# A change to a kernel

A Trainium2 kernel in raw Bass. Each change is traced through the code before it is run; then its result is given, and at the end why.

## The inputs

The reference program's inputs, by name, type and shape:

~~~text
x: float32 [8, 256, 256]
ctx_1024: float32 [8, 120, 256]
mask_1x1xSxS2_ik0: int32 [1, 1, 256, 120]
L0_xattn_w_q: float32 [256, 256]
L0_xattn_w_k: float32 [256, 256]
L0_xattn_w_v: float32 [256, 256]
L0_xattn_w_o: float32 [256, 256]
L0_ffn_gate_w: float32 [256, 64]
L0_ffn_shared_gate_w: float32 [256, 1]
L0_ffn_shared_gate_up_w: float32 [256, 1024]
L0_ffn_shared_down_w: float32 [512, 256]
L0_ffn_expert_gate_up_w: float32 [64, 256, 256]
L0_ffn_expert_down_w: float32 [64, 128, 256]
L1_xattn_W_q: float32 [256, 256]
L1_xattn_b_q: float32 [256]
L1_xattn_W_k: float32 [256, 256]
L1_xattn_b_k: float32 [256]
L1_xattn_W_v: float32 [256, 256]
L1_xattn_b_v: float32 [256]
L1_xattn_W_o: float32 [256, 256]
L1_xattn_b_o: float32 [256]
L1_ffn_gate_weight: float32 [32, 256]
L1_ffn_gate_bias: float32 [32]
L1_ffn_w_gate: float32 [32, 256, 128]
L1_ffn_w_up: float32 [32, 256, 128]
L1_ffn_w_down: float32 [32, 128, 256]
L1_ffn_shared_w_gate: float32 [256, 128]
L1_ffn_shared_w_up: float32 [256, 128]
L1_ffn_shared_w_down: float32 [128, 256]
L1_ffn_anchor_w_gate: float32 [16, 256, 64]
L1_ffn_anchor_w_up: float32 [16, 256, 64]
L1_ffn_anchor_w_down: float32 [16, 64, 256]
~~~

## The kernel

This version passes the check below. Parts that the changes do not touch are left out, as marked.

~~~python
import numpy as np
import concourse.bass as bass
from concourse import mybir
from contextlib import ExitStack
F32 = mybir.dt.float32
I32 = mybir.dt.int32
U32 = mybir.dt.uint32
ALU = mybir.AluOpType
ACT = mybir.ActivationFunctionType
AX = mybir.AxisListType
P = 128
D = 256
NT = 16
NB = 8
SK = 120
H = 16
ROW = 280
E0 = 64
CAP = 128
R1 = 32
NA = 16
E1 = R1 + NA
T1 = 127
TA = 31
K0 = 8
K1 = 7
Q = 4
NEW = 22
EARLY, BESIDE = 1, 3
FRONT, HELD = 4, 18
NBX = 7
NYT = 6
BIG = 65536.0
SEG = 17
DUM = R1 * SEG
SEG_A = DUM + 1
DUM_A = SEG_A + NA * SEG
BIG1 = 131072.0
OFF = 30000.0
NEG = -3.0e38
EPS = 1e-5
NTL = T1 + TA
AHEAD, EVERY = 48, 4
NU = 2 * NT
LEAD = 7
NR = 33856
def constants():
# ... lines 48 to 51 left out
    parts = [
        ("ident", (p == j)),
        ("upper", (p < j)),
        ("ones", np.ones((P, P))),
# ... lines 56 to 73 left out
def tile_order():
    order, anchors = list(range(AHEAD)), list(range(T1, NTL))
    for i in range(AHEAD, T1):
        order.append(i)
        if (i + 1 - AHEAD) % EVERY == 0:
            order.append(anchors.pop(0))
    return order + anchors
ORDER = tile_order()
ROUTED = ORDER.index(T1 - 1) + 1
FIRST_A = ORDER.index(T1)
def beside(i, late):
    i -= late
    m = i + FRONT if i < 0 else FRONT + i // 3
    if (i >= 0 and i % 3) or not 0 <= m < 12 * (BESIDE - EARLY):
        return None, 0
    g, m = EARLY + m // 12, m % 12
    return (("gate", "up")[m % 2], 4 * g + m // 2) if m < 8 else ("down", 4 * g + m - 8)
class Once:
    def __init__(self, engine, sems):
        self.engine, self.sems, self.had = engine, sems, {}
    def wait_ge(self, name, n):
        if n > self.had.get(name, 0):
            self.engine.wait_ge(self.sems[name], n)
            self.had[name] = n
class Chain:
    def __init__(self, sem):
        self.sem, self.n = sem, 0
    def up(self):
        self.n += 1
        return self.sem, 1
WNAMES = ["wq0", "wk0", "wv0", "wo0", "wq1", "wk1", "wv1", "wo1"]
SIGNALS = (
# ... lines 106 to 111 left out
    + ["p_z", "p_va", "p_set", "p_y", "p_xc"]
    + ["s_kt", "s_tr", "s_q", "s_v", "s_s", "s_t", "s_o", "s_wo", "s_h2t", "s_rt", "s_ps"]
    + ["s_gu", "s_dn", "s_ta", "s_g", "s_t2", "s_y", "s_tot", "s_tab"]
    + ["a_own", "a_kt", "a_ln", "a_ht", "a_q", "a_ex", "a_pt", "a_rc", "a_ln2", "a_h2t", "a_d", "a_sig", "a_ew", "a_sco"]
    + ["a_ss", "a_sl", "a_at", "a_yt"]
    + ["dv", "d_ln", "d_h", "d_v", "d_cap", "d_mx", "d_pt", "d_cx", "d_x", "d_ln2", "d_hr", "d_lg", "d_sn", "d_sel", "d_ps"]
    + ["d_sum", "d_ri", "d_as", "d_add", "d_xt", "d_wc", "d_di", "d_ac", "d_kt", "d_bq", "d_xc", "d_tot", "d_pad", "d_cnt"]
    + ["d_tab", "d_xf", "d_out"]
)
def build(nc, a, out):
    place = constants()[1]
    ncst = sum(n for _, n in place.values())
    buf0 = nc.dram_tensor("buf0", [E0 * P, ROW], F32)
    buf1 = nc.dram_tensor("buf1", [(DUM_A + 1) * P, ROW], F32)
    yb0 = nc.dram_tensor("yb0", [(2048 + P) * Q, D], F32)
    yb1 = nc.dram_tensor("yb1", [(2048 + P) * Q, D], F32)
    yba = nc.dram_tensor("yba", [2048, D], F32)
    x_d = a["x"].rearrange("b s d -> (b s) d").rearrange("(n p) d -> p n d", p=P)
    out_d = out.rearrange("b s d -> (b s) d").rearrange("(n p) d -> p n d", p=P)
    with ExitStack() as ctx:
        def sb(name, shape, dt=F32):
            return ctx.enter_context(nc.sbuf_tensor(name, shape, dt))
        PS = ctx.enter_context(nc.psum_tensor("PS", [P, 8, 512], F32))
        C = sb("C", [P, ncst])
        def cst(name):
            o, n = place[name]
            return C[:, o:o + n]
        ident, upper, ones = cst("ident"), cst("upper"), cst("ones")
        X = sb("X", [P, NT, D])
        H2T = sb("H2T", [P, 2, NT * P])
        WS1 = sb("WS1", [P, 768])
        BX = sb("BX", [P, 4, ROW])
        XT = sb("XT", [P, 3, 2, P])
        SL = sb("SL", [P, 2, P])
        AC = sb("AC", [P, 3, P])
        AT = sb("AT", [P, 2, P])
        YT = sb("YT", [P, 3, D])
        DF = sb("DF", [P, 4])
        WC = sb("WC", [P, 8])
        DI = sb("DI", [P, NTL], I32)
        TE = sb("TE", [P, NTL])
        TI = sb("TI", [P, NTL], I32)
        JK = sb("JK", [P, 2, 2, 8])
        SS_ = sb("SS_", [P, 2, 512])
        AS_ = sb("AS_", [P, 4, 512])
        BO = sb("BO", [1, D])
        BQK = sb("BQK", [P, 4])
        GB = sb("GB", [P, R1])
        WR1 = sb("WR1", [P, 2, R1])
        SIG = sb("SIG", [P, NT])
        ST = sb("ST", [P, 4, 2, 6])
        MV = sb("MV", [P, 4, 2, 2])
        NW = sb("NW", [P, 4, 2, 2])
        MX = sb("MX", [P, 3, 8])
        BKM = sb("BKM", [P, 2])
        T2_ = sb("T2_", [P, 4, 64])
        KEY = sb("KEY", [P, 4, 64])
        SUM = sb("SUM", [P, 2, 64])
        M8 = sb("M8", [P, 4, 8])
        G8 = sb("G8", [P, 4, 4, 8])
        GS = sb("GS", [P, 4, 16])
        R8 = sb("R8", [P, 4, 2, 8])
        IX = sb("IX", [P, 4, 8], U32)
# ... lines 175 to 177 left out
        RI = sb("RI", [P, 6, 8], I32)
        K8 = sb("K8", [P, 4, 8])
        Z = sb("Z", [P, ROW])
        TU = sb("TU", [P, NTL], I32)
        PAD = sb("PAD", [P, E1], I32)
        TOT = sb("TOT", [P, E1])
        TIL = sb("TIL", [P, E1])
        CUM = sb("CUM", [P, E1])
        CNT = sb("CNT", [P, 8])
        CMP = sb("CMP", [P, E1])
        CNTG = sb("CNTG", [P, 4, 4])
        R = sb("R", [P, NR])
        at = [0]
        def reg(n):
            at[0] += n
            return R[:, at[0] - n:at[0]]
        CT = reg(1920).rearrange("p (c n) -> p c n", c=2)
        for_l0 = at[0]
        CAPM = reg(2 * SK).rearrange("p (n k) -> p n k", n=2)
        MSK = reg(2 * SK).rearrange("p (n k) -> p n k", n=2).bitcast(I32)
        MF = reg(2 * SK).rearrange("p (n k) -> p n k", n=2)
        LG = reg(256).rearrange("p (s e) -> p s e", s=4)
# ... lines 200 to 202 left out
        YLA = reg(4096)
        KALL = reg(3840).rearrange("p (c b e k) -> p c b e k", c=2, b=NB, e=2)
        AW0R = reg(4 * 512)
        AW0 = AW0R.rearrange("p (w c n) -> p w c n", w=4, c=2)
        YL = [YLA[:, 1024 * i:1024 * i + 1024] for i in range(3)]
        lo = at[0]
        HH = reg(2 * 512).rearrange("p (s n d) -> p s n d", s=2, n=2)
        HT = reg(2 * 512).rearrange("p (s c t) -> p s c t", s=2, c=2)
        QT = reg(2 * 512).rearrange("p (s c t) -> p s c t", s=2, c=2)
        VAR = reg(NB * 512)
        VA = VAR.rearrange("p (b g e n) -> p b g e n", b=NB, g=8, e=2)
        VAQ = VAR.rearrange("p (b g q d) -> p b g q d", b=NB, g=8, q=4)
        SM = reg(3 * 960).rearrange("p (s h k) -> p s h k", s=3, h=8)
        PT = reg(4 * 512).rearrange("p (s h t) -> p s h t", s=4, h=4)
        CXT = reg(2 * 256).rearrange("p (s c t) -> p s c t", s=2, c=2)
        RCT = reg(2 * 256).rearrange("p (s n) -> p s n", s=2)
        HR = reg(6 * ROW).rearrange("p (s n) -> p s n", s=6)
        BV = reg(D)
        RP = reg(256).rearrange("p (s e) -> p s e", s=4)
        SEL = reg(256).rearrange("p (s e) -> p s e", s=4)
        EQ = reg(12 * R1).rearrange("p (s n) -> p s n", s=2)
# ... lines 224 to 232 left out
        EWR = [R[:, o:o + 768] for o in ring_at]
        BXS = [BX[:, i, :] for i in range(4)] + [R[:, NR - ROW * i:NR - ROW * i + ROW] for i in (3, 2, 1)]
        YTS = [YT[:, i, :] for i in range(3)] + [AS_[:, 3, 0:D], AS_[:, 3, D:2 * D], AS_[:, 2, D:2 * D]]
# ... lines 236 to 239 left out
        WA = R[:, 24576:28672].rearrange("p (l n) -> p l n", l=NA)
        WD = R[0:64, 28672:32768].rearrange("p (l n) -> p l n", l=NA)
        YF = R[:, 0:NT * Q * D].rearrange("p (s n) -> p s n", s=NT)
        YA = R[:, 24576:24576 + NT * D].rearrange("p (s n) -> p s n", s=NT)
        CM3 = SG0R[:, 0:E1 * 16].rearrange("p (e j) -> p e j", j=16)
        PADF = SG0R[:, E1 * 16:E1 * 17]
# ... lines 246 to 253 left out
        S = {name: ctx.enter_context(nc.semaphore(name)) for name in SIGNALS}
        def chunks(name):
            return a[name].rearrange("(c p) n -> p c n", p=P)
        def aw(l, i):
            return (AW1 if l else AW0)[:, i, :, :]
        def ps_scores(l, u, half):
            return PS[:, (2 * u + half) % 3 if l else half, :].rearrange("p (h k) -> p h k", k=P)[:, :, 0:SK]
        spot = {}
        def misc(*key):
            return PS[:, spot[key], 0:256]
        def two(ap):
            return ap.rearrange("p (c t) -> p c t", c=2)
        def mm(e, out_, pairs):
            for i, (left, right) in enumerate(pairs):
                m = e.matmul(out_, left, right, start=(i == 0), stop=(i == len(pairs) - 1))
            return m
        def tr2(e, out_, src):
            e.transpose(out_[:, 0:128], src[:, 0:128], ident)
            return e.transpose(out_[:, 128:256], src[:, 128:256], ident)
        def pause(n):
            for _ in range(n):
                yield
        def step(active):
            for g in list(active):
                if next(g, "end") == "end":
                    active.remove(g)
        def result(i):
            j = i - E0
            s = i % NYT if j < 0 else j % NYT
            return s, i // NYT + 1 if j < 0 else (E0 - s + NYT - 1) // NYT + j // NYT + 1
        def all_back(w, i):
            for k in range(i - NYT + 1, i + 1):
                s, n = result(k)
                w.wait_ge(f"yt{s}", 16 * n)
        def width(i):
            return P if ORDER[i] < T1 else 64
        def scattered(w, l, n):
            if l or n >= 0:
                s = n % 6
                w.wait_ge(f"sc{s}", (n // 6 + 1) * 128 if l == 0 else (3 if s < 4 else 2) * 128 + (n // 6 + 1) * 112)
        def waits_x(w, l, n):
            if l == 0:
                w.wait_ge(f"l_x{n // 4}", 16)
            elif n in (0, 2):
                w.wait_ge("d_xc", n // 2 + 1)
            else:
                w.wait_ge("p_xc", 1 if n == 1 else n - 1)
        def sweep(l, main, prepare, finish, first, behind):
            active = [first] if first is not None else []
            for u in range(4 - LEAD, NU + 1):
                if (u + LEAD) % 4 == 0 and (u + LEAD) // 4 < NB:
                    active.append(prepare((u + LEAD) // 4))
                for slot in range(6):
                    main(u, slot)
                    if slot == 4 and u % 2 and 0 <= u - 2:
                        active.append(finish((u - 2) // 2, active))
                    elif u == NU and slot == 5:
                        active.append(finish(NT - 1, active))
                    step(active)
                    if u >= NU - 5 and (slot % 2 or u == NU):
                        step(active)
            active.extend(behind)
            while active:
                step(active)
        block = ctx.enter_context(nc.Block())
        @block.tensor
        def _(e):
            w = Once(e, S)
            def attention(l, behind, ready):
                wq, wk, wv, wo = (aw(l, i) for i in range(4))
                turns = [5, 7]
                reader = {}
                def bank(*key, sem, n):
                    b = turns.pop(0)
                    turns.append(b)
                    if b in reader:
                        w.wait_ge(*reader[b])
                    reader[b] = (sem, n)
                    spot[(l,) + key] = b
                    return PS[:, b, 0:256]
                w.wait_ge(f"l_{WNAMES[4 * l + 1]}", 16)
                w.wait_ge("l_ct", 16)
                if l:
                    w.wait_ge("d_xt", E0)
                    w.wait_ge("d_ac", E0)
                    w.wait_ge("a_yt", E0)
                    w.wait_ge("d_as", 16)
                    w.wait_ge("d_ps", 16)
                    w.wait_ge("d_lg", 16)
                def keys_out(c):
                    for half in range(2):
                        mm(e, PS[:, 2 * c + half, 0:480],
                           [(wk[:, k, c * P:c * P + P], CT[:, k, half * 480:half * 480 + 480]) for k in range(2)]).then_inc(
                               S["s_kt"], 1)
                def values_out(b):
                    w.wait_ge(f"l_{WNAMES[4 * l + 2]}", 16)
                    m = bank("v", b, sem="d_v", n=8 * l + b + 1)
                    mm(e, m[0:SK, :], [(CT[:, k, b * SK:b * SK + SK], wv[:, k, :]) for k in range(2)]).then_inc(S["s_v"], 1)
                def rows_in(b, i):
                    w.wait_ge("l_c", 16)
                    w.wait_ge("d_h", 16 * l + 2 * b + i + 1)
                    tr2(e, bank("ht", 2 * b + i, sem="a_ht", n=16 * l + 2 * b + i + 1), HH[:, b % 2, i, :]).then_inc(S["s_tr"], 1)
                def queries(b, c):
                    w.wait_ge(f"l_{WNAMES[4 * l]}", 16)
                    w.wait_ge("a_ht", 16 * l + 2 * b + 2)
                    m = bank("q", b, c, sem="a_q", n=16 * l + 2 * b + c + 1)
                    mm(e, m, [(wq[:, k, c * P:c * P + P], HT[:, b % 2, k, :]) for k in range(2)]).then_inc(S["s_q"], 1)
                def prepare(b):
                    yield from pause(13)
                    for i in range(2):
                        rows_in(b, i)
                        yield from pause(4)
                    yield from pause(4)
                    for c in range(2):
                        queries(b, c)
                        yield from pause(4)
                    if b + 1 < NB:
                        values_out(b + 1)
                def scores(u):
                    n, b, s = u // 2, u // 4, (u // 4) % 2
                    w.wait_ge("a_q", 16 * l + 2 * b + 2)
                    w.wait_ge("a_kt", 4 * l + 4)
                    w.wait_ge("d_kt", 4 * l + 4)
                    if l == 0:
                        w.wait_ge("d_cap", 2 * u)
                    elif u:
                        w.wait_ge("a_ex", 64 + max(1, 2 * u - 1))
                    for c in range(2):
                        for half in range(2):
                            r = slice(32 * (2 * (u % 2) + half), 32 * (2 * (u % 2) + half) + 32)
                            x = e.matmul(ps_scores(l, u, half)[:, 2 * c:2 * c + 2, :], QT[r, s, c, (n % 2) * P:(n % 2) * P + P],
                                         KALL[r, c, b, :, :], start=True, stop=True)
                            if c:
                                x.then_inc(S["s_s"], 1)
                def turn(u, half):
                    z = u % 3
                    w.wait_ge("a_ex", 64 * l + 2 * u + half + 1)
                    if u:
                        if l == 0:
                            w.wait_ge("a_pt", 2 * (u - 1) + half + 1)
                        elif half == 0:
                            w.wait_ge("a_pt", 64 + u)
                        else:
                            w.wait_ge("d_pt", u)
                    for i in range(4):
                        x = e.transpose(PS[0:SK, 3 + half, i * P:i * P + P], SM[:, z, 4 * half + i, :], ident)
                    x.then_inc(S["s_t"], 1)
                def values(u):
                    n = u // 2
                    b = n // 2
                    if l == 0:
                        w.wait_ge("a_pt", 2 * u + 2)
                    else:
                        w.wait_ge("a_pt", 64 + u + 1)
                        w.wait_ge("d_pt", u + 1)
                    w.wait_ge("d_v", 8 * l + b + 1)
                    if n:
                        w.wait_ge("d_cx", 16 * l + n)
                    for what in range(2):
                        for side in range(2):
                            for half in range(2):
                                r = 2 * (u % 2) + half
                                for c in range(2):
                                    q = (r + 2 * c) % 4
                                    left = VA[0:SK, b, 4 * c + r, side, :] if what == 0 else \
                                        cst("pair")[0:SK, 32 * side:32 * side + 32]
                                    x = e.matmul(PS[32 * q:32 * q + 32, 6, 256 * what + P * c:256 * what + P * c + P], left,
                                                 PT[0:SK, 2 * (u % 2) + half, 2 * c + side, :],
                                                 start=(side == 0), stop=(side == 1))
                    x.then_inc(S["s_o"], 1)
                def finish(n, active):
                    s, k = n % 4, n % 2
                    yield from pause(3)
                    pairs = [(CXT[:, k, c, :], wo[:, c, :]) for c in range(2)]
                    w.wait_ge("d_cx", 16 * l + n + 1)
                    w.wait_ge(f"l_{WNAMES[4 * l + 3]}", 48)
                    if l:
                        w.wait_ge("l_small", 128)
                        pairs.append((ones[0:1, :], BO[0:1, :]))
                    mm(e, bank("wo", n, sem="d_x", n=16 * l + n + 1), pairs).then_inc(S["s_wo"], 1)
                    yield from pause(11)
                    w.wait_ge("d_hr", 16 * l + n + 1)
                    tr2(e, bank("h2t", n, sem="a_h2t", n=16 * l + n + 1), HR[:, n % 6, 0:D]).then_inc(S["s_h2t"], 1)
                    yield from pause(3)
                    w.wait_ge("a_h2t", 16 * l + n + 1)
                    if l == 0:
                        w.wait_ge("l_wr0", 16)
                        m = bank("rt", n, sem="d_lg", n=n + 1)
                        mm(e, m[:, 0:65], [(H2T[:, i, n * P:n * P + P], WR0[:, i, :]) for i in range(2)]).then_inc(S["s_rt"], 1)
                        yield from pause(6)
                    else:
                        w.wait_ge("l_small", 128)
                        m = bank("rt", n, sem="a_sco", n=n + 1)
                        mm(e, m[:, 0:R1], [(H2T[:, i, n * P:n * P + P], WR1[:, i, :]) for i in range(2)]).then_inc(S["s_rt"], 1)
                        yield from pause(14)
                    wd = E1 if l else 64
                    w.wait_ge("d_sel", 16 * l + n + 1)
                    if l:
                        w.wait_ge("d_sum", 17 + n)
                    elif n:
                        w.wait_ge("d_sum", n)
                    else:
                        w.wait_ge("p_set", 1)
                    m = bank("ps", n, sem="d_ps", n=16 * l + n + 1)
                    mm(e, m[:, 0:wd], [(upper, SEL[:, s, 0:wd]), (ones, SUM[:, k, 0:wd])]).then_inc(S["s_ps"], 1)
                    done.add(n)
                    ready.add(n)
                def main(u, slot):
                    v, ahead = u - 1, 0 <= u + 1 < NU
                    if u == NU:
                        if slot == 0:
                            values(u - 2)
                        elif slot == 1:
                            turn(v, 0)
                            turn(v, 1)
                        elif slot == 3:
                            values(v)
                    elif slot == 1 and 0 <= u - 2 < NU:
                        values(u - 2)
                    elif slot == 2 and 0 <= v < NU:
                        turn(v, 0)
                    elif slot == 3:
                        if 0 <= v < NU:
                            turn(v, 1)
                        if ahead and u >= 0:
                            scores(u + 1)
                done = set()
                keys_out(0)
                for i in range(2):
                    rows_in(0, i)
                keys_out(1)
                for c in range(2):
                    queries(0, c)
                scores(0)
                values_out(0)
                values_out(1)
                if l:
                    w.wait_ge("d_add", 16)
                else:
                    turns.append(2)
                    reader[2] = "d_kt", 4
                def tables():
                    while NT - 1 not in done:
                        yield
                    w.wait_ge("d_sum", 33)
                    m = bank("tot", sem="d_tot", n=1)
                    mm(e, m[:, 0:E1], [(ones, SUM[:, 0, 0:E1])]).then_inc(S["s_tot"], 1)
                    yield from pause(10)
                    w.wait_ge("d_cnt", 4)
                    bank("tab", sem="d_tab", n=1)
                    m = PS[:, spot[1, "tab"], :]
                    for o, col in ((0, 3), (NTL, 2)):
                        e.matmul(m[:, o:o + T1], CNT[:, col:col + 1].broadcast_to([P, P]), ident[:, 0:T1], start=True, stop=True)
                        x = e.matmul(m[:, o + T1:o + NTL], CNT[:, col + 4:col + 5].broadcast_to([P, P]), ident[:, 0:TA],
                                     start=True, stop=True)
                    x.then_inc(S["s_tab"], 1)
                sweep(l, main, prepare, finish, None, behind + ([tables()] if l else []))
            def shared(l, nchunk, gate, up, down, ready, groups):
                k = nchunk * groups[0]
                for g in groups:
                    while NT - 1 not in ready:
                        yield
                    rhs = [H2T[:, c, g * 512:g * 512 + 512] for c in range(2)]
                    w.wait_ge("a_h2t", 16 * l + 4 * g + 4)
                    if l == 0:
                        w.wait_ge("l_s0", 32 if g < EARLY else 64)
                        w.wait_ge("d_cap", 64)
                        w.wait_ge("a_pt", 64)
                    else:
                        w.wait_ge("l_small", 128)
                        w.wait_ge("a_ex", 128)
                        w.wait_ge("a_pt", 96)
                        w.wait_ge("d_pt", 32)
                    w.wait_ge("d_cx", 16 * l + 16)
                    z0 = k
                    for i in range(nchunk):
                        ws = k % 2
                        if k == 1:
                            w.wait_ge("d_ps", 16)
                            w.wait_ge("d_lg", 16)
                        if k > 1:
                            w.wait_ge("d_as", 16 * l + k - 1)
                        mm(e, PS[:, 2 * ws, :], [(gate(c, i), rhs[c]) for c in range(2)])
                        mm(e, PS[:, 2 * ws + 1, :], [(up(c, i), rhs[c]) for c in range(2)]).then_inc(S["s_gu"], 1)
                        k += 1
                        yield from pause(6)
                    for j in range(4):
                        n, bk = 4 * g + j, (4, 6)[j % 2]
                        w.wait_ge("d_as", 16 * l + k)
                        if n > 1:
                            w.wait_ge("d_add", 16 * l + n - 1)
                        mm(e, PS[:, bk, 0:256],
                           [(AS_[:, (z0 + i) % 4, j * P:j * P + P], down(i)) for i in range(nchunk)]).then_inc(S["s_dn"], 1)
                        yield from pause(3)
            ready0 = set()
            attention(0, [shared(0, 4, lambda c, i: SG0[:, c, i * P:i * P + P],
                                 lambda c, i: SG0[:, c, 512 + i * P:512 + i * P + P], lambda i: SD0[:, i, :],
                                 ready0, range(EARLY))], ready0)
            def turn_rows(i):
                j = i if i < E0 else i - E0
                w.wait_ge(f"bx{i % NBX}", 16 * (i // NBX + 1))
                if j > 1:
                    w.wait_ge("d_xt", i - 1)
                tr2(e, PS[:, j % 2, 0:256], BXS[i % NBX][:, 0:D]).then_inc(S["s_ta"], 1)
            w.wait_ge("d_as", 4 * EARLY)
            w.wait_ge("d_add", 4 * EARLY)
            w.wait_ge("d_lg", 16)
            w.wait_ge("d_ps", 16)
            def shared_step(what, k):
                if what == "down":
                    g, j = k // 4, k % 4
                    w.wait_ge("d_as", 4 * g + 4)
                    if j > 1:
                        w.wait_ge("d_add", k - 1)
                    mm(e, PS[:, 6 + j % 2, 0:256],
                       [(AS_[:, i, j * P:j * P + P], SD0L[:, i, :]) for i in range(4)]).then_inc(S["s_dn"], 1)
                    return
                g, i = k // 4, k % 4
                rhs = [H2T[:, c, g * 512:g * 512 + 512] for c in range(2)]
                w.wait_ge("l_s0", 64)
                w.wait_ge("d_add", 4 * g)
                if what == "gate":
                    w.wait_ge("a_ss", k)
                    mm(e, PS[:, 6, :], [(SG0L[:, c, i * P:i * P + P], rhs[c]) for c in range(2)])
                else:
                    w.wait_ge("d_as", k)
                    mm(e, PS[:, 7, :], [(SG0L[:, c, 512 + i * P:512 + i * P + P], rhs[c]) for c in range(2)]).then_inc(
                        S["s_gu"], 1)
            w.wait_ge("a_h2t", 16)
            for i in range(-FRONT, E0 + 3):
                if 0 <= i < E0:
# ... lines 585 to 613 left out
            def shared_behind():
                def half(g, weights):
                    w.wait_ge("l_small", 128)
                    w.wait_ge("a_h2t", 16 + 4 * g + 4)
                    w.wait_ge("a_ex", 128)
                    w.wait_ge("a_pt", 96)
                    w.wait_ge("d_pt", 32)
                    if g > 1:
                        w.wait_ge("d_as", 16 + g - 1)
                    return mm(e, PS[:, 2 * (g % 2) + (weights is su1), :],
                              [(weights[:, c, :], H2T[:, c, g * 512:g * 512 + 512]) for c in range(2)])
                def downs(g):
                    w.wait_ge("d_cx", 32)
                    w.wait_ge("d_as", 16 + g + 1)
                    for j in range(4):
                        if g and j % 2 == 0:
                            w.wait_ge("d_add", 16 + 4 * (g - 1) + j + 2)
                        o = 256 * (j % 2)
                        e.matmul(PS[:, (4, 6)[j // 2], o:o + 256], AS_[:, g, j * P:j * P + P], sd1,
                                 start=True, stop=True).then_inc(S["s_dn"], 1)
# ... lines 634 to 659 left out
            w.wait_ge("a_sco", 16)
            w.wait_ge("d_cx", 32)
            regs = {}
            for i in range(NTL + 3):
# ... lines 664 to 681 left out
                if 0 <= i - 2 < NTL:
                    j, wd = i - 2, width(i - 2)
                    w.wait_ge("d_ac", E0 + j + 1)
                    if j > 1:
                        w.wait_ge("a_at", j - 1)
                    e.transpose(PS[0:wd, 6 + j % 2, 0:P], AC[:, j % 2, 0:wd], ident).then_inc(S["s_t2"], 1)
                if 0 <= i - 3 < NTL:
                    j, wd = i - 3, width(i - 3)
# ... lines 690 to 696 left out
        def _(e):
            w = Once(e, S)
            def clears():
                w.wait_ge("p_z", 1)
                b0f = buf0.rearrange("a b -> (a b)").rearrange("(p r n) -> p r n", p=P, n=ROW)
                y0f, y1f = (y.rearrange("a b -> (a b)").rearrange("(p r n) -> p r n", p=P, n=D) for y in (yb0, yb1))
                for r in range(0, 64, 8):
                    e.dma_start(b0f[:, r:r + 8, :], Z[:, :].unsqueeze(1).broadcast_to([P, 8, ROW])).then_inc(S["z_b0"], 16)
                for k in range(17):
                    w.wait_ge("s_s", 2 * k + 2)
                    rs = slice(4 * k, 4 * k + 4)
                    e.dma_start(y0f[:, rs, :], Z[:, 0:D].unsqueeze(1).broadcast_to([P, 4, D])).then_inc(S["z_y0"], 16)
                    e.dma_start(y1f[:, rs, :], Z[:, 0:D].unsqueeze(1).broadcast_to([P, 4, D])).then_inc(S["z_y1"], 16)
            def w_load(i):
                dst, src, sem = (AW1 if i > 3 else AW0)[:, i % 4, :, :], chunks(WNAMES[i]), S["l_" + WNAMES[i]]
                if i % 4 < 3:
                    e.dma_start(dst, src).then_inc(sem, 16)
                else:
                    e.dma_start(dst[:, 0, :], src[:, 0, :]).then_inc(sem, 16)
                    e.dma_start(dst[0:64, 1, :], src[64:P, 1, :]).then_inc(sem, 16)
                    e.dma_start(dst[64:P, 1, :], src[0:64, 1, :]).then_inc(sem, 16)
            def x_load(i):
                e.dma_start(X[:, 4 * i:4 * i + 4, :], x_d[:, 4 * i:4 * i + 4, :]).then_inc(S[f"l_x{i}"], 16)
# ... lines 720 to 738 left out
            def w1_load(g):
                es = slice(4 * g, 4 * g + 4)
                e.dma_start(W1[:, es, :], a["w1"][:, es, :]).then_inc(S[f"w1_{g}"], 16)
            def e0_load(i):
                s = i % NEW
                if 5 <= i < NEW:
                    w.wait_ge("s_s", 64)
                    w.wait_ge("s_o", 32)
                    w.wait_ge("s_wo", 16)
                if i >= NEW:
                    w.wait_ge("s_y", i - NEW + 1)
                e.dma_start(EWR[s], a["ew"][i]).then_inc(S[f"ew{s // 2}"], 16)
# ... lines 751 to 757 left out
            def bx0_load(i):
                if i >= NBX:
                    w.wait_ge("s_ta", i - NBX + 1)
                    w.wait_ge("d_wc", i - NBX + 1)
                elif i >= 4:
                    w.wait_ge("s_dn", 4 * EARLY)
                e.dma_start(BXS[i % NBX], buf0[i * P:i * P + P, :]).then_inc(S[f"bx{i % NBX}"], 16)
# ... lines 765 to 806 left out
            def pad(x):
                w.wait_ge("d_pad", 1)
                r = e.value_load(PAD[0:1, x:x + 1], min_val=0, max_val=DUM_A * P)
                e.dma_start(buf1[bass.ds(r, P), :], Z[:, :]).then_inc(S["pad_s"], 16)
# ... lines 811 to 835 left out
            def yf_load(n):
                if n == 0:
                    w.wait_ge("s_y", E0 + ROUTED)
                    all_back(w, E0 + ROUTED - 1)
                e.dma_start(YF[:, 2 * n:2 * n + 2, :], yv1p[:, 2 * n:2 * n + 2, :]).then_inc(S[f"w1_{n}"], 16)
# ... lines 841 to 855 left out
        def _(e):
# ... lines 857 to 862 left out
            def scatter(l, n):
# ... lines 864 to 867 left out
                for k in range(K1 if l else K0):
                    keep_pace(l)
                    e.indirect_dma_start(
                        out=(buf1 if l else buf0)[:, :], out_offset=bass.IndirectOffsetOnAxis(
                            ap=RI[:, n % 6, k:k + 1].bitcast(U32), axis=0),
                        in_=HR[:, n % 6, :], in_offset=None,
                        bounds_check=((DUM_A + 1) if l else E0) * P - 1, oob_is_err=False).then_inc(S[f"sc{n % 6}"], 16)
                    yield from pause(1 + k % 2)
            at_now = [0, 0]
            def main(u, slot):
                at_now[:] = [u, slot]
            def keep_pace(l):
                u, slot = at_now
                if 0 <= u < NU:
                    if l == 0:
                        w.wait_ge(("d_cap", "d_cap", "d_mx", "d_mx", "a_ex", "a_ex")[slot], 2 * u + (1, 2, 1, 2, 2, 2)[slot])
                    else:
                        w.wait_ge(("d_mx", "a_ex", "d_mx", "a_ex", "a_ex", "a_ex")[slot], 64 + 2 * u + (1, 1, 2, 2, 2, 2)[slot])
            def finish_of(l):
                def finish(n, active):
                    yield from pause(38 if l else 30)
                    yield from scatter(l, n)
                return finish
            def nothing(*_):
                yield
            sweep(0, main, nothing, finish_of(0), None, [])
            def put_back(i):
                w.wait_ge("a_yt", i + 1)
                w.wait_ge("d_di", i + 1)
                e.indirect_dma_start(
                    out=yba[:, :], out_offset=bass.IndirectOffsetOnAxis(ap=DI[:, i - E0:i - E0 + 1].bitcast(U32), axis=0),
                    in_=YTS[result(i)[0]], in_offset=None, bounds_check=2047, oob_is_err=False).then_inc(
                        S[f"yt{result(i)[0]}"], 16)
            def add_back(i, yb, same):
                w.wait_ge("a_yt", i + 1)
                w.wait_ge("d_di", i + 1)
                if same is not None:
                    slot, n = result(same)
                    w.wait_ge(f"yt{slot}", 16 * n)
                j = i if i < E0 else i - E0
                e.indirect_dma_start(
                    out=yb[:, :], out_offset=bass.IndirectOffsetOnAxis(ap=DI[:, j:j + 1].bitcast(U32), axis=0),
                    in_=(YTS0 if i < E0 else YTS)[result(i)[0]], in_offset=None, bounds_check=(2048 + P) * Q - 1,
                    oob_is_err=True, compute_op=ALU.add).then_inc(S[f"yt{result(i)[0]}"], 16)
# ... lines 912 to 914 left out
            def y_add():
                for n in range(NT):
                    if n not in (0, 2):
                        yl = YL[n % 3]
                        w.wait_ge(f"yl{n % 3}", 16 * (n // 3 + 1))
                        e.tensor_tensor(yl[:, 0:512], yl[:, 0:512], yl[:, 512:1024], ALU.add).then_inc(*py.up())
                        w.wait_ge("p_y", py.n)
                        e.tensor_tensor(yl[:, 0:256], yl[:, 0:256], yl[:, 256:512], ALU.add).then_inc(*py.up())
                        w.wait_ge("p_y", py.n)
                        w.wait_ge("d_add", 16 if n >= 4 * BESIDE else 4 * BESIDE)
                        e.tensor_tensor(X[:, n, :], X[:, n, :], yl[:, 0:256], ALU.add).then_inc(S["p_xc"], 1)
                    yield from pause(4)
# ... lines 927 to 939 left out
        def _(e):
# ... lines 941 to 946 left out
            def attention(l, behind, ready):
                def rstd(s, m, sem):
                    ve, rs = NW[:, s, 0, 0:m], NW[:, s, 1, 0:m]
                    e.activation(ve, ve, ACT.Ln).then_inc(*own.up())
                    w.wait_ge("a_own", own.n)
                    e.activation(rs, ve, ACT.Exp, scale=-0.5).then_inc(S[sem], 1)
                def keys_in(half):
                    w.wait_ge("s_kt", 4 * l + half + 1)
                    src = PS[:, half, 0:480].rearrange("p (b k) -> p b k", b=4)
                    for side in range(2):
                        dst = KALL[:, 0, 4 * half:4 * half + 4, side, :]
                        if l == 0:
                            w.wait_ge("l_c", 16)
                            e.activation(dst, src, ACT.Copy, scale=cst("side")[:, side:side + 1]).then_inc(S["a_kt"], 1)
                        else:
                            w.wait_ge("d_bq", 2)
                            e.activation(dst, src, ACT.Identity, bias=BKM[:, side:side + 1],
                                         scale=cst("side")[:, side:side + 1]).then_inc(S["a_kt"], 1)
                def spread(b):
                    w.wait_ge("d_ln", 8 * l + b + 1)
                    rstd(b % 2, 2, "a_ln")
                def rows_in(b, i):
                    w.wait_ge("s_tr", 16 * l + 2 * b + i + 1)
                    if b > 1:
                        w.wait_ge("s_q", 16 * l + 2 * b - 2)
                    e.copy(HT[:, b % 2, :, i * P:i * P + P], two(misc(l, "ht", 2 * b + i))).then_inc(S["a_ht"], 1)
                def queries_in(b, c):
                    w.wait_ge("s_q", 16 * l + 2 * b + c + 1)
                    if b > 1:
                        w.wait_ge("s_s", 64 * l + 8 * (b - 1))
                    if l == 0:
                        e.activation(QT[:, b % 2, c, :], misc(l, "q", b, c), ACT.Copy, scale=0.25).then_inc(S["a_q"], 1)
                    else:
                        w.wait_ge("d_bq", 2)
                        e.activation(QT[:, b % 2, c, :], misc(l, "q", b, c), ACT.Identity, bias=BQK[:, c:c + 1],
                                     scale=0.25).then_inc(S["a_q"], 1)
# ... lines 983 to 989 left out
                def prepare(b):
                    yield from pause(6)
                    spread(b)
                    yield from pause(7)
                    for i in range(2):
                        rows_in(b, i)
                        yield from pause(4)
                    yield from pause(4)
                    for c in range(2):
                        queries_in(b, c)
                        yield from pause(4)
                def exps(u, half):
                    z = u % 3
                    src = SM[:, z, 4 * half:4 * half + 4, :] if l == 0 else ps_scores(l, u, half)
                    w.wait_ge("d_mx", 64 * l + 2 * u + half + 1)
                    if l and u > 2:
                        w.wait_ge("s_t", 64 + 2 * (u - 3) + half + 1)
                    for i in range(4):
                        h = 4 * half + i
                        x = e.activation(SM[:, z, h, :], src[:, i, :], ACT.Exp, bias=MX[:, z, h:h + 1])
                    x.then_inc(S["a_ex"], 1)
                def turned(u, half):
                    r = 2 * (u % 2) + half
                    w.wait_ge("s_t", 64 * l + 2 * u + half + 1)
                    if u > 1:
                        w.wait_ge("s_o", 32 * l + u - 1)
                    e.copy(PT[0:SK, r, :, :], PS[0:SK, 3 + half, :].rearrange("p (h t) -> p h t", h=4)).then_inc(S["a_pt"], 1)
                def rest(n):
                    s = n % 2
                    w.wait_ge("s_o", 32 * l + 2 * n + 2)
                    if n > 1:
                        w.wait_ge("d_cx", 16 * l + n - 1)
                    e.activation(RCT[:, s, :], PS[:, 6, 256:512], ACT.Ln).then_inc(*own.up())
                    w.wait_ge("a_own", own.n)
                    e.activation(RCT[:, s, :], RCT[:, s, :], ACT.Exp, scale=-1.0).then_inc(S["a_rc"], 1)
                def finish(n, active):
                    s, hr = n % 4, HR[:, n % 6, :]
                    yield from pause(9)
                    w.wait_ge("d_ln2", 16 * l + n + 1)
                    rstd(2 + n % 2, 1, "a_ln2")
                    yield from pause(7)
                    w.wait_ge("s_h2t", 16 * l + n + 1)
                    if l:
                        w.wait_ge("s_gu", 16)
                    e.copy(H2T[:, :, n * P:n * P + P], two(misc(l, "h2t", n))).then_inc(S["a_h2t"], 1)
                    yield
                    scattered(w, l, n - 6)
# ... lines 1037 to 1077 left out
            def pad(x):
                w.wait_ge("d_pad", 1)
                r = e.value_load(PAD[0:1, x:x + 1], min_val=0, max_val=DUM_A * P)
                e.dma_start(buf1[bass.ds(r, P), :], Z[:, :]).then_inc(S["pad_t" if x < 8 else "pad_a"], 16)
# ... lines 1082 to 1098 left out
            def yt_out(i):
                j = i if i < E0 else i - E0
                w.wait_ge("s_y", i + 1)
                w.wait_ge("d_wc", i + 1)
                slot, n = result(i)
                if n > 1:
                    w.wait_ge(f"yt{slot}", 16 * (n - 1))
                if slot > 2:
                    w.wait_ge("s_dn", 4 * EARLY if i < E0 else 32)
                e.activation((YTS0 if i < E0 else YTS)[slot], PS[:, 4 + j % 2, 0:256], ACT.Copy, scale=WC[:, j % 8:j % 8 + 1]).then_inc(
                    S["a_yt"], 1)
# ... lines 1110 to 1127 left out
                def gate(g):
                    w.wait_ge("s_gu", 16 + g + 1)
                    w.wait_ge("d_as", 16 + g - 1)
                    e.activation(SS_[:, g % 2, :], PS[:, 2 * (g % 2), :], ACT.Silu).then_inc(S["a_ss"], 1)
# ... lines 1132 to 1150 left out
            def wa_load(g):
                ls = slice(2 * g, 2 * g + 2)
                e.dma_start(WA[:, ls, :], a["wa"][:, ls, :]).then_inc(S["wa"], 16)
                e.dma_start(WD[:, ls, :], a["wd"][:, ls, :]).then_inc(S["wa"], 16)
# ... lines 1155 to 1181 left out
        def _(e):
# ... lines 1183 to 1185 left out
            def attention(l, route, rows, behind, ready):
                def values_in(b):
                    m = misc(l, "v", b)[0:SK, :].rearrange("p (g e d) -> p g e d", g=8, e=2)
                    w.wait_ge("s_v", 8 * l + b + 1)
                    if l == 0:
                        w.wait_ge("p_va", 1)
                        e.tensor_copy(VAQ[0:SK, b, :, 0:4:3, :], m).then_inc(S["d_v"], 1)
                    else:
                        w.wait_ge("s_o", 32)
                        e.tensor_tensor(VAQ[0:SK, b, :, 0:4:3, :], m, BV[0:SK, :].rearrange("p (g e d) -> p g e d", g=8, e=2),
                                        ALU.add).then_inc(S["d_v"], 1)
                def cap_values():
                    w.wait_ge("l_mask", 16)
                    e.tensor_scalar(MF, MSK, 0.0, None, ALU.is_equal).then_inc(*dv.up())
                    w.wait_ge("dv", dv.n)
                    e.tensor_scalar(CAPM, MF, NEG, -NEG, ALU.mult, ALU.add).then_inc(*dv.up())
                    w.wait_ge("dv", dv.n)
                    e.scalar_tensor_tensor(out=CAPM, in0=MF, scalar=-1.0e9, in1=CAPM, op0=ALU.mult, op1=ALU.add).then_inc(*dv.up())
                    w.wait_ge("dv", dv.n)
                def keys_in():
                    for half in range(2):
                        w.wait_ge("s_kt", 4 * l + half + 3)
                        src = PS[:, 2 + half, 0:480].rearrange("p (b k) -> p b k", b=4)
                        for side in range(2):
                            dst, keep = KALL[:, 1, 4 * half:4 * half + 4, side, :], cst("side")[:, side:side + 1]
                            if l == 0:
                                e.tensor_scalar(dst, src, keep, None, ALU.mult).then_inc(S["d_kt"], 1)
                            else:
                                e.tensor_scalar(dst, src, BQK[:, 3:4], keep, ALU.add, ALU.mult).then_inc(S["d_kt"], 1)
# ... lines 1215 to 1254 left out
                def cap(u, half):
                    n, z = u // 2, u % 3
                    w.wait_ge("s_s", 2 * u + half + 1)
                    if u > 2:
                        w.wait_ge("s_t", 2 * (u - 3) + half + 1)
                    e.scalar_tensor_tensor(
                        out=SM[:, z, 4 * half:4 * half + 4, :], in0=ps_scores(l, u, half), scalar=-1.0e9,
                        in1=CAPM[:, n % 2, :].unsqueeze(1).broadcast_to([P, 4, SK]),
                        op0=ALU.max, op1=ALU.min).then_inc(S["d_cap"], 1)
                def highest(u, half):
                    z, hs = u % 3, slice(4 * half, 4 * half + 4)
                    if l == 0:
                        w.wait_ge("d_cap", 2 * u + half + 1)
                    else:
                        w.wait_ge("s_s", 64 + 2 * u + half + 1)
                    if u > 2:
                        w.wait_ge("a_ex", 64 * l + 2 * (u - 3) + half + 1)
                    e.tensor_reduce(MX[:, z, hs], ps_scores(l, u, half) if l else SM[:, z, hs, :], AX.X, ALU.max,
                                    negate=True).then_inc(S["d_mx"], 1)
                def turned(u):
                    w.wait_ge("s_t", 64 + 2 * u + 2)
                    if u > 1:
                        w.wait_ge("s_o", 32 + u - 1)
                    e.tensor_copy(PT[0:SK, 2 * (u % 2) + 1, :, :], PS[0:SK, 4, :].rearrange("p (h t) -> p h t", h=4)).then_inc(
                        S["d_pt"], 1)
                def divide(n):
                    s = n % 2
                    w.wait_ge("a_rc", 16 * l + n + 1)
                    w.wait_ge("s_o", 32 * l + 2 * n + 2)
                    if n > 1:
                        w.wait_ge("s_wo", 16 * l + n - 1)
                    e.tensor_tensor(CXT[:, s, :, :], two(PS[:, 6, 0:256]), two(RCT[:, s, :]), ALU.mult).then_inc(S["d_cx"], 1)
                def finish(n, active):
                    gs = 2 + n % 2
# ... lines 1289 to 1294 left out
                    scattered(w, l, n - 6)
                    e.tensor_scalar(HR[:, n % 6, 0:D], X[:, n, :], MV[:, gs, 0, 0:1], NW[:, gs, 1, 0:1],
                                    ALU.subtract, ALU.mult).then_inc(S["d_hr"], 1)
                    yield from pause(8)
# ... lines 1299 to 1344 left out
            def route0(n):
                s = n % 4
                hr = HR[:, n % 6, :]
                m = misc(0, "rt", n)
                w.wait_ge("s_rt", n + 1)
# ... lines 1350 to 1380 left out
            def rows0(n):
                s, k = n % 4, n % 2
                PO = misc(0, "ps", n)[:, 0:64]
# ... lines 1384 to 1401 left out
                e.tensor_scalar(RI[:, n % 6, :], K8[:, s, :], -1.0, BIG, ALU.mult, ALU.add).then_inc(S["d_ri"], 1)
            def add0(n, bank):
                e.scalar_tensor_tensor(out=X[:, n, :], in0=PS[:, bank, 0:256], scalar=SIG[:, n:n + 1], in1=X[:, n, :],
                                       op0=ALU.mult, op1=ALU.add).then_inc(S["d_add"], 1)
            ready0 = set()
# ... lines 1407 to 1431 left out
            def xt_copy(i):
                j = i if i < E0 else i - E0
                w.wait_ge("s_ta", i + 1)
                if j > 2:
                    w.wait_ge("s_g", i - 2)
                e.tensor_copy(XT[:, j % 3, :, :], two(PS[:, j % 2, 0:256])).then_inc(S["d_xt"], 1)
# ... lines 1438 to 1461 left out
            def y_add(n):
                yl = YL[n % 3]
                w.wait_ge(f"yl{n % 3}", 16 * (n // 3 + 1))
                e.tensor_tensor(yl[:, 0:512], yl[:, 0:512], yl[:, 512:1024], ALU.add).then_inc(*dv.up())
                w.wait_ge("dv", dv.n)
                e.tensor_tensor(yl[:, 0:256], yl[:, 0:256], yl[:, 256:512], ALU.add).then_inc(*dv.up())
                w.wait_ge("dv", dv.n)
                w.wait_ge("d_add", 4 * BESIDE)
                e.tensor_tensor(X[:, n, :], X[:, n, :], yl[:, 0:256], ALU.add).then_inc(S["d_xc"], 1)
            def last_gated(i):
                k = 4 * BESIDE + i
                w.wait_ge("a_ss", k + 1)
                w.wait_ge("s_gu", k + 1)
                w.wait_ge("s_dn", 4 * BESIDE)
                e.tensor_tensor(AS_[:, i, :], SS_[:, k % 2, :], PS[:, 2 * (k % 2) + 1, :], ALU.mult).then_inc(S["d_as"], 1)
            def route1(n):
                s, z = n % 4, n % 2
                hr = HR[:, n % 6, :]
                sco, scb, mk = T1_[:, s, 0:R1], T2_[:, s, 0:R1], KEY[:, s, 0:40]
                idf, gs = hr[:, 256:264], GS[:, s, 0:10]
# ... lines 1482 to 1585 left out
            def totals():
                w.wait_ge("s_tot", 1)
                e.tensor_copy(TOT[:, :], misc(1, "tot")[:, 0:E1]).then_inc(S["d_tot"], 1)
                w.wait_ge("d_tot", 1)
                w.wait_ge("s_wo", 32)
                e.tensor_tensor(PADF[:, :], TOT[:, :], cst("nb1"), ALU.subtract).then_inc(*dv.up())
                w.wait_ge("dv", dv.n)
                e.tensor_scalar(PAD[:, :], PADF[:, :], BIG1, None, ALU.add).then_inc(S["d_pad"], 1)
            def rows1(n):
# ... lines 1595 to 1597 left out
                PO = misc(1, "ps", n)[:, 0:E1]
# ... lines 1599 to 1613 left out
                def gated(g):
                    w.wait_ge("a_ss", 16 + g + 1)
                    w.wait_ge("s_gu", 16 + g + 1)
                    w.wait_ge("s_dn", 16)
                    e.tensor_tensor(AS_[:, g, :], SS_[:, g % 2, :], PS[:, 2 * (g % 2) + 1, :], ALU.mult).then_inc(S["d_as"], 1)
                def add(g):
                    for j in (0, 2):
                        n = 4 * g + j
                        w.wait_ge("s_dn", 16 + n + 2)
                        e.tensor_tensor(X[:, n:n + 2, :], two(PS[:, (4, 6)[j // 2], :]), X[:, n:n + 2, :], ALU.add).then_inc(
                            S["d_add"], 2)
# ... lines 1625 to 1690 left out
            def yf_add(g):
                ns = slice(2 * g, 2 * g + 2)
                w.wait_ge(f"w1_{g}", 32)
                e.tensor_tensor(YF[:, ns, 0:512], YF[:, ns, 0:512], YF[:, ns, 512:1024], ALU.add).then_inc(*dv.up())
                w.wait_ge("dv", dv.n)
                w.wait_ge("d_add", 32)
                e.tensor_tensor(X[:, ns, :], X[:, ns, :], YF[:, ns, 256:512], ALU.add).then_inc(*dv.up())
                w.wait_ge("dv", dv.n)
                e.tensor_tensor(X[:, ns, :], X[:, ns, :], YF[:, ns, 0:256], ALU.add).then_inc(S["d_xf"], 1)
# ... lines 1700 to 1719 left out
def by_partition(gate, up, down=None):
    n = gate.shape[0]
    both = np.stack([gate.reshape(n, 2, P, -1), up.reshape(n, 2, P, -1)], 3)
    a = both.transpose(2, 0, 1, 3, 4).reshape(P, n, -1)
    return a if down is None else np.concatenate([a, down.transpose(1, 0, 2)], 2)
def kernel(**inputs):
# ... lines 1726 to 1752 left out
    for name, v in arrays.items():
        v = np.ascontiguousarray(v)
        feed["in_" + name] = v
        args[name] = nc.dram_tensor("in_" + name, v.shape, mybir.dt.from_np(v.dtype), kind="ExternalInput").ap()
    out = nc.dram_tensor("out_0", (NB, 256, D), F32, kind="ExternalOutput").ap()
# ... lines 1758 to 1761 left out
~~~

## The check

Each version is built for the chip and then run in the instruction-level simulator with its race detector on. The run must end, and the outputs must be finite and agree with the reference within bounds. A version can fail by a data race, a semaphore race, a deadlock, NaN or inf, wrong values, a read of memory that it has not written, or a refusal by the build. The simulator fills memory that was never written with NaN and refuses most reads of bytes that still belong to an earlier tile.

## Change 1, to the kernel above

~~~diff
--- before.py
+++ after.py
@@ -385,6 +385,9 @@
                                          KALL[r, c, b, :, :], start=True, stop=True)
                             if c:
                                 x.then_inc(S["s_s"], 1)
+                def keep_warm(n):
+                    for i in range(n):
+                        e.transpose(PS[:, 5, 256 + P * (i % 2):256 + P * (i % 2) + P], ident, ident)
                 def turn(u, half):
                     z = u % 3
                     w.wait_ge("a_ex", 64 * l + 2 * u + half + 1)
@@ -402,6 +405,7 @@
                     n = u // 2
                     b = n // 2
                     if l == 0:
+                        keep_warm(3)
                         w.wait_ge("a_pt", 2 * u + 2)
                     else:
                         w.wait_ge("a_pt", 64 + u + 1)
@@ -432,9 +436,12 @@
                         pairs.append((ones[0:1, :], BO[0:1, :]))
                     mm(e, bank("wo", n, sem="d_x", n=16 * l + n + 1), pairs).then_inc(S["s_wo"], 1)
                     yield from pause(11)
+                    keep_warm(3)
                     w.wait_ge("d_hr", 16 * l + n + 1)
                     tr2(e, bank("h2t", n, sem="a_h2t", n=16 * l + n + 1), HR[:, n % 6, 0:D]).then_inc(S["s_h2t"], 1)
                     yield from pause(3)
+                    if l == 0:
+                        keep_warm(3)
                     w.wait_ge("a_h2t", 16 * l + n + 1)
                     if l == 0:
                         w.wait_ge("l_wr0", 16)
~~~

### Trace

1. The hunks in order:
   - `keep_warm(n)` is new. It issues n fp32 transposes of `ident` into `PS[:, 5, 256:384]` and `PS[:, 5, 384:512]` alternately, with no wait and no increment.
   - `values(u)`, layer 0: `keep_warm(3)` goes before the `a_pt` wait.
   - `finish`, both layers: `keep_warm(3)` goes before the `d_hr` wait.
   - `finish`, layer 0: another goes between the `h2t` transpose and the `a_h2t` wait.

2. Operands. The output is 128 x 128 fp32 in PSUM, inside one 2 KiB bank, and both inputs are SBUF views of `C`. The existing `tr2` has the same form. Is `ident` loaded? `rows_in(0, 0)` has already executed `w.wait_ge("l_c", 16)` on this queue before any sweep slot. That closes it.

3. Values. Does anything read bank 5 columns 256:512? `misc` and `bank` use 0:256. Only `tab` is wider: 2 * NTL = 316 columns. `tables()` begins after `NT - 1` is in `done`, which follows every `keep_warm` in `finish`, and TensorE completes matmuls in program order. No value is overwritten.

4. Accumulation. Could a transpose's clearing of `has_written` bits split an open group in bank 5? Each `mm` issues all its matmuls in one Python call without a yield, and `keep_warm` never falls inside one. No group is broken.

5. Who else touches bank 5? `turns = [5, 7]`, and later `[5, 7, 2]` in layer 0. `bank()` waits on the former reader only when the same bank comes round again: `if b in reader: w.wait_ge(*reader[b])`. `keep_warm` bypasses that. Columns are disjoint, but the Trainium skill's PSUM page says a TensorE write and a ScalarE or VectorE read of one bank and quadrant collide even at disjoint columns. Is a read of bank 5 pending at some call?

6. Bank hand-run, layer 0. Preamble: ht0 5, ht1 7, q(0,0) 5, q(0,1) 7, v0 5, v1 7. `turns` is then [5, 7], and 2 is appended, giving [5, 7, 2].
   The sweep starts at u = 4 - 7 = -3 and appends `prepare(1)` there, since (-3 + 7) % 4 == 0.
   - After `pause(13)`, step 14 (u = -1, slot 1) makes ht2 in bank 5.
   - Step 18 (u = -1, slot 5) makes ht3 in bank 7.
   - Eight yields later, step 26 (u = 1, slot 1) makes q(1,0) in bank 2.
   - Step 30 (u = 1, slot 5) makes q(1,1) in bank 5, with reader `("a_q", 4)`.
   - Step 34 (u = 2, slot 3) makes v2 in bank 7.

7. First `values` call: `slot == 1 and 0 <= u - 2`, so u = 2, slot 1, `values(0)`. Main runs before that slot's step. What does TensorE issue between q(1,1) and here? At u = 2 slot 0 main does nothing and `prepare(1)` is in its pause. No finish exists yet, because the first is appended at u = 3, slot 4. So the three transposes follow the q(1,1) matmuls directly, into bank 5, before `w.wait_ge("a_pt", 2)`.

8. What reads q(1,1)? ScalarE: `w.wait_ge("s_q", 4)`, then `e.activation(QT[:, 1, 1, :], misc(0, "q", 1, 1), ...)` from `PS[:, 5, 0:256]`, incrementing `a_q` to 4. It starts after the second q(1,1) matmul, on partitions 0 to 127. Has TensorE waited for `a_q` >= 4? `scores(2)` waited for `a_q` 2 only, since b = 0, and 4 is next required by `scores(4)` at u = 3. Nothing orders the read with the new writes, whichever comes first.

9. Middle and late trips. In `finish`, `tr2(... bank("h2t", n) ...)` is followed by `keep_warm` ahead of `a_h2t`. Whenever rotation gives h2t bank 5, ScalarE's `e.copy(H2T..., misc(l, "h2t", n))` is unordered with it. In layer 1, with two banks, the call before `d_hr` similarly lacks a wait for a bank 5 reader such as `d_x` or `a_q`. The shape repeats up to n = 15.

10. Does any added call stall the queue? It has no waits, and later semaphore counts are unchanged, so no deadlock.

11. Weighing: values, accumulation and legality hold. The unordered ScalarE read of bank 5 beside the transposes at u = 2 is present on every schedule and is met first. The neighbouring code also keeps to whole banks: `downs(g)` waits for `d_add` before either half of banks 4 and 6. The forecast is a PSUM bank conflict; the remaining doubt is a detector that compares only bytes.

Verdict before the run: it fails with a data race (chance of passing: 13 in 100).

### Result

The version failed with a data race.

~~~text
PsumBankConflict: PSUM bank conflict (core 0): Activation READ(PS) and the earlier PE WRITE(PS) both use PSUM bank 5, partitions 0-31, and nothing orders them: the earlier instruction is PE instruction #51 and engine Activation is only synchronized with PE instructions through #48.
Prior Instruction I-122 :  PE Matmult out=[dt.float32@PS_set+2816:[[4096, 128], [1, 128]]] in=[dt.float32@C_set:[[892, 128], [1, 128]], dt.float32@C_set:[[892, 128], [1, 128]]] start_tensor_calc=True stop_tensor_calc=True is_transpose=True tile_size=(128, 128) tile_position=(0, 0) 
Current Instruction I-15953 : ACT Activation wait:S[s_q]>=4 out=[dt.float32@R_set+16768:[[33856, 128], [1, 256]]] in=[dt.float32@PS_set+2560:[[4096, 128], [1, 256]], 0, 0.25, 0] func=ActivationFunctionType.Copy  update:S[a_q]++1
~~~

## Trying a fix

Steps 7 and 8 found this: PS_set+2816 is bank 5, column 256, written by `keep_warm`; the Activation read at 2560, waiting `s_q` >= 4, is q(1,1). Each call needs a bank whose reader was awaited; step 9's calls in `finish` share the slip.

~~~diff
--- before.py
+++ after.py
@@ -386,7 +386,7 @@
                             if c:
                                 x.then_inc(S["s_s"], 1)
-                def keep_warm(n):
+                def keep_warm(b, n):
                     for i in range(n):
-                        e.transpose(PS[:, 5, 256 + P * (i % 2):256 + P * (i % 2) + P], ident, ident)
+                        e.transpose(PS[:, b, 256 + P * (i % 2):256 + P * (i % 2) + P], ident, ident)
                 def turn(u, half):
                     z = u % 3
@@ -406,5 +406,6 @@
                     b = n // 2
                     if l == 0:
-                        keep_warm(3)
+                        w.wait_ge("a_pt", 2 * u + 1)
+                        keep_warm(3, 3)
                         w.wait_ge("a_pt", 2 * u + 2)
                     else:
@@ -437,14 +438,15 @@
                     mm(e, bank("wo", n, sem="d_x", n=16 * l + n + 1), pairs).then_inc(S["s_wo"], 1)
                     yield from pause(11)
-                    keep_warm(3)
+                    m = bank("h2t", n, sem="a_h2t", n=16 * l + n + 1)
+                    keep_warm(spot[l, "h2t", n], 3)
                     w.wait_ge("d_hr", 16 * l + n + 1)
-                    tr2(e, bank("h2t", n, sem="a_h2t", n=16 * l + n + 1), HR[:, n % 6, 0:D]).then_inc(S["s_h2t"], 1)
+                    tr2(e, m, HR[:, n % 6, 0:D]).then_inc(S["s_h2t"], 1)
                     yield from pause(3)
                     if l == 0:
-                        keep_warm(3)
+                        m = bank("rt", n, sem="d_lg", n=n + 1)
+                        keep_warm(spot[l, "rt", n], 3)
                     w.wait_ge("a_h2t", 16 * l + n + 1)
                     if l == 0:
                         w.wait_ge("l_wr0", 16)
-                        m = bank("rt", n, sem="d_lg", n=n + 1)
                         mm(e, m[:, 0:65], [(H2T[:, i, n * P:n * P + P], WR0[:, i, :]) for i in range(2)]).then_inc(S["s_rt"], 1)
                         yield from pause(6)
~~~

`a_pt` 2u + 1 frees bank 3 before `values(u)` warms it, and `turn(u + 1, 0)` comes later. In `finish`, `bank()` waits for the former reader before the transposes, with its rotation unchanged. Every added or moved wait stands beside waits already required before the next real write, so no deadlock should arise. The remaining risk is a reader in a left-out line that the recorded count does not cover, which is small. Chance of passing: 91 in 100.

The patched version passed the check.

The run confirms that the warming calls pass with the waits in this order; no run tested the hunks one by one, and nothing was run on a chip. The patch cures the fault in all three calls. It gives up filler during the wait for `a_pt` 2u + 1 and, in `finish`, during `bank()`'s wait for the former reader. The printed code shows no further place to mend.

## Why change 1 failed

The rule that decides is one PSUM bank × quadrant, not bytes; it comes from the message and from the Trainium skill's PSUM page. Before the change, every write of TensorE to bank 5 in `attention` went through `bank()`, which waits for the former reader.

On a chip, if the accesses overlap, the skill page gives `PSUM_COLLISION` (status 1004) and mostly wrong read data. That is not run here, but overlap is likely, since the transposes directly follow the matmuls that release the read.

The trace in hindsight. The forecast was right. Steps 6 to 8 decided it: a recount of the slots and of banks [5, 7, 2] agrees, and so do the instruction numbers in the message. Step 11 is false in a side remark: "`downs(g)` waits for `d_add` before either half" holds only from g = 1, since the code says `if g and j % 2 == 0`. The result settles the doubt about "a detector that compares only bytes": it compares banks and partitions. The further places in step 9 were not reached by the failing run. The patched version does not have them, because each warming call in `finish` now follows `bank(...)` for the bank it writes.

To carry over. When filler transposes are added to TensorE's queue, check for each call that it is ordered, before or after, with every read or write by another engine of the same PSUM bank and quadrant, even where the filler writes columns nobody reads. Here that means TensorE has waited for the bank's last reader.
